# A change to a kernel

A Trainium2 kernel in raw Bass. Each change is traced through the code before it is run; then its result is given, and at the end why.

## The inputs

From the reference program:

~~~python
kernel_name = 'mk_gnn_preln_d2_gnn_r8_d3d61d'
~~~

The reference program's inputs, by name, type and shape:

~~~text
x: float32 [1250, 1024]
src: int32 [20000]
dst: int32 [20000]
edge_weight: float32 [20000]
L0_gnn_wenc: float32 [500, 1024]
L0_gnn_benc: float32 [500]
L0_gnn_wdec: float32 [1024, 500]
L0_gnn_bdec: float32 [1024]
L0_gnn_conv_weight: float32 [500, 500]
L0_gnn_lin_weight: float32 [500, 500]
L1_gnn_W: float32 [1024, 1024]
L1_gnn_b: float32 [1024]
~~~

## The kernel

This version passes the check below. Parts that the changes do not touch are left out, as marked.

~~~python
from contextlib import ExitStack
import concourse.bass as bass
from concourse import mybir
ALU = mybir.AluOpType
ACT = mybir.ActivationFunctionType
AX = mybir.AxisListType.X
F32 = mybir.dt.float32
F32R = mybir.dt.float32r
F16 = mybir.dt.float16
BF16 = mybir.dt.bfloat16
I32 = mybir.dt.int32
N = 1250
E = 20000
DIM = 1024
EMB = 500
PB = 125
NB = 10
FB = 4
KB = 8
NG = 5
GN = 250
# ... lines 22 to 29 left out
HW = NWIN // 2 + 1
# ... lines 31 to 33 left out
GSCALE = 1024.0
MAGIC = 12582912.0
CH = E // PB
NT = 1264
# ... lines 38 to 43 left out
R1 = 5984
RA = R1 + 13120
A_SLOT = 10016
RC = RA + NG * A_SLOT
RH = RC + 25024
H_SLOT = 8000
RW = RH + NG * H_SLOT
RZ = RW + 32000
Z_SLOT = 16000
RN = RZ + 2 * Z_SLOT
RX = RN + 4064
RG = RW + NB * 4096
RB = RG + NB * 4096
REND = 225152
QUART = 8192
UNIT = 2016
RFREE = R1 + 7 * QUART
# ... lines 61 to 65 left out
    def __init__(self, sem, events, by=1):
        self.sem = sem
        self.by = by
        self.events = list(events)
        self.values = {e: (i + 1) * by for i, e in enumerate(self.events)}
        self.n = 0
    def at(self, *event):
        return self.sem, self.values[event]
    def up(self, *event):
        assert self.events[self.n] == event, (self.events[self.n], event)
        self.n += 1
        return self.sem, self.by
class Steps:
    def __init__(self, sem):
        self.sem = sem
        self.n = 0
    def up(self):
        self.n += 1
        return self.sem, 1
    def now(self):
        return self.sem, self.n
def f32(ap):
    return ap.bitcast(F32)
def build(nc, x, src, dst, ew, dst_s, sd_rows, w_rows, wenc, benc, conv, lin, wdec, W, b, out):
    ctx = ExitStack()
    def sem(name):
        return ctx.enter_context(nc.semaphore(name))
    def signal(name, events, by=1):
        return Signal(sem(name), events, by)
    def at(name, offset, shape, dt):
        return nc.alloc_sbuf_tensor_at(name, shape, dt, offset=SBUF0 + offset)
# ... lines 97 to 115 left out
    stats = small("stats", [128, NB, 2, 6], F32, 4)
    mv = small("mv", [128, NB, 2], F32, 4)
    col = {name: small(name, [128, NB], F32, 4) for name in
# ... lines 119 to 135 left out
    CT = at("CT", RH - NB * 2 * NT, [128, NB, NT], F16)
# ... lines 137 to 139 left out
    hlo, hhi = ([h_all[:, g, i] for g in range(NG)] for i in range(2))
# ... lines 141 to 167 left out
    lnlo = at("lnlo", RZ + Z_SLOT, [128, FB, EMB], F32R)
    lnhi = at("lnhi", RZ + Z_SLOT + 8000, [128, FB, EMB], F32R)
    h2hi = at("h2hi", RW, [128, NB, EMB], F32R)
    h2lo = at("h2lo", RW + 20000, [128, NB, EMB], F32R)
# ... lines 172 to 190 stand in the diff
    RQ = RFREE + 3 * UNIT
    raw_at = {"B11": R1, "B22": R1 + QUART, "B12": R1 + 2 * QUART, "B21": R1 + 3 * QUART, "S1": R1 + 4 * QUART,
              "S6": R1 + 5 * QUART, "S7": R1 + 6 * QUART}
    B32 = {name: at(f"{name}_32", o, [128, 4, 512], F32) for name, o in raw_at.items()}
# ... lines 195 to 218 left out
    ps_all = ctx.enter_context(nc.psum_tensor("ps", [128, 8, 512], F32))
    ps = [ps_all[:, i, :] for i in range(8)]
# ... lines 221 to 238 left out
    assert [i for h in hots for i in h] == list(range(NBATCH))
    turn_at = {2: 2, 3: 2, 4: 6, 5: 7, 6: 9, 7: 10, 8: 13, 9: 14}
# ... lines 241 to 247 stand in the diff
    before8 = {item: SEQ[n - 8] if n >= 8 else None for n, item in enumerate(SEQ)}
    def turn_bank(k, h):
        return 5 - h if k in (1, 3, 5) else 6 + h
    AGGS = ((0, 1), (2,), (3, 4))
    agg_of = [p for p, gs in enumerate(AGGS) for _ in gs]
    def agg_bank(p, fo):
        return (p * FB + fo) % 6
    def agg_put(g, fo):
        n0 = GN * (g - AGGS[agg_of[g]][0])
        return ps[agg_bank(agg_of[g], fo)][0:PB, n0:n0 + GN]
    A_CUT = (5, 5, 8, 5, 5)
    def A_part(g, q):
        return slice(A_CUT[g], NB) if q else slice(0, A_CUT[g])
    def A_hi(g, q):
        return Ahi_mid[q][:, :, :] if g == 2 else Ahi[:, g - AGGS[agg_of[g]][0], A_part(g, q), :]
    A_FIRST = [(g, q) for q in (0, 1) for g in AGGS[0]]
# ... lines 264 to 271 stand in the diff
    KC = [(k, c) for k in range(NB) for c in range(2)]
    d_d5 = signal("d_d5", [()], 16)
# ... lines 274 to 281 left out
    d_wd = signal("d_wd", [()], 16)
    d_c = signal("d_c", one(NB + 1), 16)
    d_ct = signal("d_ct", one(NB), 16)
    d_x1 = [signal(f"d_x1_{k}", [("x",), ("away",), ("biased",)], 16) for k in range(NB)]
# ... lines 286 to 311 left out
    def whi_ok(f, h):
        return whi_p.at(f, h) if (f, h) in whi_p.values else whi_a.at(f, 0)
    wlo_ok = signal("wlo_ok", one(FB))
# ... lines 315 to 321 stand in the diff
    parts_ok = signal("parts_ok", [()])
    got_sum = signal("got_sum", [()])
    flag_ok = signal("flag_ok", [()])
    hot_ok = signal("hot_ok", one(NBATCH))
# ... lines 326 to 328 left out
    cvlo_ok = signal("cvlo_ok", one(2))
    lnhi_ok = signal("lnhi_ok", [()])
    lnlo_ok = signal("lnlo_ok", [()])
    conv_done = signal("conv_done", one(NB))
# ... lines 333 to 360 stand in the diff
    glo_v = signal("glo_v", [(NB - 1, c) for c in range(2)])
    u_done = signal("u_done", [e[1:] for e in SEQ if e[0] == "u"])
    u_put = signal("u_put", [e[1:] for e in SEQ if e[0] == "u"])
    bias_ok = signal("bias_ok", one(NB))
# ... lines 365 to 367 left out
    W_SEQ = [e[1:] for e in SEQ if e[0] == "w"]
# ... lines 369 to 391 left out
    vs, As, gs = Steps(sem("vector_step")), Steps(sem("scalar_step")), Steps(sem("general_step"))
    def sync(q):
# ... lines 394 to 434 left out
        for k in range(NB):
            q.wait_ge(*diagC.at(k))
# ... lines 437 to 443 stand in the diff
        q.dma_start(bb[0:PB, :], b.to_broadcast([PB, DIM])).then_inc(*d_bb.up())
        q.wait_ge(*va_ok.at(NB - 1))
# ... lines 446 to 452 left out
        with q.If(general > 0):
            for k in range(NB):
# ... lines 455 to 461 stand in the diff
            q.dma_start(B32[name][:, :, :], W[int(name[1]) - 1, int(name[2]) - 1]).then_inc(*load.up())
        for k in range(NB):
            q.wait_ge(*bias_ok.at(k))
            q.dma_start(x1_d[k], x1[0:PB, k, :]).then_inc(*d_x1[k].up("away"))
# ... lines 466 to 471 left out
        for k in range(NB):
            q.wait_ge(*d_x1[k].at("away"))
            q.dma_start(x1b[0:PB, k, :], x1_d[k]).then_inc(*d_x1[k].up("biased"))
        for u in range(NG):
            for m, half, c in FINAL:
                k, cs = 2 * u + half, slice(512 * c, 512 * c + 512)
# ... lines 478 to 491 left out
    def gpsimd(p):
# ... lines 493 to 508 left out
        for f, h in whi_p.events:
            ks = slice(4 * h, 4 * h + 4)
            p.wait_ge(*d_we[f].at())
            p.tensor_copy(wehi[f][:, ks, :], we32[f][:, ks, :]).then_inc(*whi_p.up(f, h))
# ... lines 513 to 516 left out
        with p.If(general > 0):
# ... lines 518 to 520 left out
            p.iota(gi_d[0:PB, :], [[1, N]], base=0, channel_multiplier=0, allow_small_or_imprecise_dtypes=True
                   ).then_inc(*g_made.up(0))
# ... lines 523 to 540 stand in the diff
            one_of, other, op = {5: ((0, 0), (0, 1), ALU.add), 2: ((1, 0), (1, 1), ALU.add), 1: ((0, 0), (1, 1), ALU.add),
                                 6: ((1, 0), (0, 0), ALU.subtract), 7: ((0, 1), (1, 1), ALU.subtract)}[m]
            if u:
                p.wait_ge(*w_done.at(u - 1, m))
            p.tensor_tensor(S32[m][:, :, :], quarter(u, *one_of), quarter(u, *other), op).then_inc(*S_ok.up(u, m))
        def row_lo(u, m):
            i = {3: 0, 4: 1}.get(m)
            of = S32[m][:, :, :] if i is None else quarter(u, i, i)
            o_ap = Slo[m][:, :, :] if i is None else Ulo[u][:, 4 * i:4 * i + 4, i * PB:i * PB + PB]
            p.wait_ge(*Shi_ok.at(u, m))
            p.tensor_tensor(o_ap, of, f32(Shi[W_SEQ.index((u, m)) % 6][:, :, :]), ALU.subtract).then_inc(*Slo_ok.up(u, m))
# ... lines 552 to 571 left out
    def scalar(a):
# ... lines 573 to 594 left out
        def z_relu(k, h):
            kw = dict(scale=col["rstd"][0:PB, k:k + 1], bias=col["nb"][0:PB, k:k + 1])
            part = xn[k % NXN][0:PB, 512 * h:512 * h + 512]
            a.wait_ge(*norm_ok.at(norm_of[k]))
            a.activation(part, part, ACT.Relu, **kw).then_inc(*relu_a.up(k, h))
# ... lines 600 to 607 left out
        def enc_sigmoid(s):
            g, f = SLOTS[s][1:]
            a.wait_ge(*enc_done.at(g, f))
# ... lines 611 to 618 stand in the diff
            bank = 3 + u % 3
            v = ps[bank][0:PB, 0:500].rearrange("p (w x l a) -> p x a w l", w=WD, x=2, l=WD, a=NB)
            g, d0 = divmod(u * 25, GN)
# ... lines 622 to 625 left out
        def conv_evac_hi(k):
            a.wait_ge(*conv_done.at(k))
            a.activation(h2hi[0:PB, k, :], ps[(NE + k) % 3][0:PB, 0:EMB], ACT.Copy).then_inc(*h2hi_ok.up(k))
# ... lines 629 to 636 left out
        for s, slot in enumerate(SLOTS):
# ... lines 638 to 652 left out
            half = (len(done) + 1) // 2
# ... lines 654 to 681 left out
            if s in (17, 18):
                js = slice(2 * s - 34, 2 * s - 32)
                a.wait_ge(*d_cv.at())
                a.activation(cvhi[:, js, :], cv32[:, js, :], ACT.Copy).then_inc(*cvhi_ok.up(s - 17))
            if s == 19:
                a.wait_ge(*d_lin.at())
                a.activation(lnhi[:, :, :], ln32[:, :, :], ACT.Copy).then_inc(*lnhi_ok.up())
            if slot[0] == "conv":
                conv_evac_hi(slot[1])
        def split_A(g, q):
# ... lines 692 to 694 left out
                a.wait_ge(*conv_done.at(NB - 1))
            if g > 2:
# ... lines 697 to 706 stand in the diff
                a.wait_ge(*deg_a.at(k - 2))
            a.activation(vjunk[0:PB, :], C[0:PB, k, :], ACT.Copy, accum_out=col["deg"][0:PB, k:k + 1]
# ... lines 709 to 711 left out
        for k in range(0, NB, 2):
            degree(k)
# ... lines 714 to 745 stand in the diff
            a.activation(U_all[:, us[0]:us[-1] + 1, k, :],
                         ps[bank8["u", p, k]][:, 0:len(us) * GN].rearrange("p (g n) -> p g n", n=GN), ACT.Copy
                         ).then_inc(*u_put.up(p, k))
        def W_hi(m):
# ... lines 750 to 753 left out
            if ORDER.index(m) < 5:
                for k in range(2 * ORDER.index(m), 2 * ORDER.index(m) + 2):
                    a.wait_ge(*d_x1[k].at("away"))
            a.activation(Bhi[m][:, :, :], B32[B_OF[m]][:, :, :], ACT.Copy).then_inc(*Bhi_ok.up(m))
        def row_hi(u, m):
# ... lines 759 to 761 left out
            if m in (3, 4):
                i = m - 3
                a.wait_ge(*u_put.at(u // 2, KB - 1))
                of = U32[u][:, 4 * i:4 * i + 4, i * PB:i * PB + PB]
            else:
                a.wait_ge(*S_ok.at(u, m))
                of = S32[m][:, :, :]
# ... lines 769 to 789 left out
        for i in range(2):
            cs = slice(256 * i, 256 * i + 256)
            a.wait_ge(*half_ok.at(i))
            a.dma_start(out[k * PB + 120:(k + 1) * PB, cs], x1b[120:PB, k, cs]).then_inc(*d_side.up(i))
    def vector(v):
# ... lines 795 to 816 left out
        def with_eps(c0, c1, scale=1.0):
            return v.tensor_scalar(col["ve"][0:PB, c0:c1], mv[0:PB, c0:c1, 1], scale, EPS, ALU.mult, ALU.add)
        def norm_step(n):
            c0, c1 = NORMS[n]
            cs = slice(c0, c1)
# ... lines 822 to 854 left out
        def z_lo(k, hs=(0, 1)):
            g, i = divmod(k, 2)
            for h in hs:
                o_ap = zlo[g % 2][:, 4 * h:4 * h + 4, i * PB:i * PB + PB]
# ... lines 859 to 896 left out
        def edge_keys():
            src_i = sdw[0:HW, :, 0, :]
            K = [k[0:HW] for k in kf]
# ... lines 900 to 920 left out
            v.tensor_reduce(got[0:HW, :], K[5].rearrange("p a e -> p (a e)"), AX, ALU.add).then_inc(*key_ok.up("got"))
        def edge_weights():
            K = [k[0:HW] for k in kf]
# ... lines 924 to 927 left out
            v.tensor_tensor(K[0], ww[0:HW], kb[0:HW, 2], ALU.subtract).then_inc(*vs.up())
            v.wait_ge(*vs.now())
            v.tensor_copy(kb[0:HW, 3], K[0]).then_inc(*vs.up())
            v.wait_ge(*vs.now())
# ... lines 932 to 939 stand in the diff
        norm_stats(1)
        norm_step(0)
# ... lines 942 to 1001 left out
        with v.If(general > 0):
# ... lines 1003 to 1022 left out
            for k in range(NB):
# ... lines 1024 to 1048 left out
                for half in range(2):
# ... lines 1050 to 1053 left out
                    v.tensor_copy(g_clt[0:PB, 5 * half:5 * half + 5, :], view[:, 0:5, :]).then_inc(*g_take.up(k, f"turn{half}"))
# ... lines 1055 to 1062 left out
            last_lo()
        def split_A(g, q):
# ... lines 1065 to 1074 stand in the diff
            v.wait_ge(*diagC.at(k))
            v.tensor_reduce(col["deg"][0:PB, k:k + 1], C[0:PB, k, :], AX, ALU.add).then_inc(*deg_v.up(k))
        y, t, t2, deg = (col[name][0:PB, :] for name in ("ry", "rt", "rt2", "dr"))
        v.wait_ge(*deg_a.at(NB - 2))
        v.wait_ge(*deg_v.at(NB - 1))
        v.tensor_tensor(deg, col["deg"][0:PB, :], col["degx"][0:PB, :], ALU.add).then_inc(*dr_ok.up())
        v.wait_ge(*sq_ok.at())
        v.reciprocal(y, col["sq"][0:PB, :]).then_inc(*vs.up())
        v.wait_ge(*vs.now())
        v.tensor_tensor(t, y, y, ALU.mult).then_inc(*vs.up())
        v.wait_ge(*vs.now())
        v.tensor_tensor(t2, t, deg, ALU.mult).then_inc(*vs.up())
        v.wait_ge(*vs.now())
        v.tensor_scalar(t, t2, -0.5, 1.5, ALU.mult, ALU.add).then_inc(*vs.up())
        v.wait_ge(*vs.now())
        v.tensor_tensor(col["dinv"][0:PB, :], t, y, ALU.mult).then_inc(*dinv_ok.up())
# ... lines 1091 to 1100 stand in the diff
                for k in range(3 * fo, min(NB, 3 * fo + 3)):
                    if k:
# ... lines 1103 to 1112 stand in the diff
            v.tensor_scalar(col["dr"][0:PB, :], col["dinv"][0:PB, :], GSCALE, None, ALU.mult).then_inc(*gs.up())
            for j in range(3):
                v.wait_ge(*gs.now())
                ins = v.tensor_copy(dq[0:PB, :, j], col["dr"][0:PB, :])
                if j < 2:
                    ins.then_inc(*gs.up())
                    v.wait_ge(*gs.now())
                    v.tensor_tensor(col["dr"][0:PB, :], col["dr"][0:PB, :], dq[0:PB, :, j], ALU.subtract).then_inc(*gs.up())
# ... lines 1121 to 1126 left out
            v.tensor_scalar(col["vx"][0:PB, :], col["dr"][0:PB, :], 1.0 / GSCALE, None, ALU.mult).then_inc(*gs.up())
            v.wait_ge(*gs.now())
        v.wait_ge(*va_ok.at(NB - 1))
        v.tensor_tensor(col["vx"][0:PB, :], col["va"][0:PB, :], col["vx"][0:PB, :], ALU.add).then_inc(*vs.up())
# ... lines 1131 to 1149 stand in the diff
            if n == 1:
                v.tensor_tensor(t, y, y, ALU.mult).then_inc(*vs.up())
            if n == 2:
                v.tensor_tensor(t2, t, var, ALU.mult).then_inc(*vs.up())
            if n == 3:
                v.tensor_scalar(t, t2, -0.5, 1.5, ALU.mult, ALU.add).then_inc(*vs.up())
# ... lines 1156 to 1193 stand in the diff
        v.wait_ge(*dsc_ready)
        for k in range(NB):
            v.wait_ge(*(glo_p.at(k, 1) if k < NB - 1 else glo_v.at(k, 1)))
            v.scalar_tensor_tensor(x1[0:PB, k, :], bb[0:PB, :], col["vb"][0:PB, k:k + 1], x1[0:PB, k, :], ALU.mult, ALU.add
                                   ).then_inc(*bias_ok.up(k))
        v.tensor_scalar(col["dr"][0:PB, :], col["dsc"][0:PB, :], -1.0, None, ALU.mult).then_inc(*vs.up())
        minus_ready = vs.now()
        def W_sum(m, o, one_of, other, op):
            v.tensor_tensor(B32[o][:, :, :], B32[one_of][:, :, :], B32[other][:, :, :], op).then_inc(*Bsum_ok.up(m))
# ... lines 1203 to 1241 left out
    def tensor(t):
        def mm(o_ap, lhsT, rhs, start, stop):
            return t.matmul(o_ap, lhsT, rhs, start=start, stop=stop)
# ... lines 1245 to 1268 left out
        def enc(s, ws):
            g, f = SLOTS[s][1:]
            i = g % 2
            o_ap = slot_bank(s)[0:PB, 0:GN]
# ... lines 1273 to 1325 left out
        def conv_block(s, ws):
# ... lines 1327 to 1332 left out
            for j in range(FB):
                L, H = hlo[g][0:PB, j, n0:n0 + PB], hhi[g][0:PB, j, n0:n0 + PB]
# ... lines 1335 to 1348 left out
        def adj_window(w):
# ... lines 1350 to 1357 left out
            S, bank = s_hot[r][:, q, :, g], ps[3 + u % 3]
# ... lines 1359 to 1407 left out
        def count_again():
# ... lines 1409 to 1412 left out
            for k in range(NB):
# ... lines 1414 to 1433 left out
                for half in range(2):
# ... lines 1435 to 1437 left out
                    ins.then_inc(*g_sums.up(k, f"turn{half}"))
        def agg_sums(step, fo):
            n = len(AGGS[step])
            return ps[agg_bank(step, fo)][0:PB, 0:n * GN].rearrange("p (g n) -> p g n", n=GN)
# ... lines 1442 to 1448 stand in the diff
                t.wait_ge(*A_put.at(NU - 1))
            o_ap, fs = agg_sums(step, fo), slice(fo * PB, fo * PB + PB)
# ... lines 1451 to 1453 left out
            for j in range(FB):
                H, L = h_all[0:PB, gs, 1, j, :], h_all[0:PB, gs, 0, j, :]
# ... lines 1456 to 1460 left out
        def agg_edges(step, fo):
            o_ap, fs = agg_sums(step, fo), slice(fo * PB, fo * PB + PB)
            g0, last = AGGS[step][0], AGGS[step][-1]
            for k in range(NB):
                hi, lo = h2hi[0:PB, k, fs], h2lo[0:PB, k, fs]
                H = Ahi_mid[k // 8][0:PB, k % 8:k % 8 + 1, :] if step == 1 else Ahi[0:PB, :, k, :]
                L = A_lo[0:PB, g0:last + 1, k * GN:(k + 1) * GN]
# ... lines 1468 to 1481 left out
        def degrees_extra():
            t.wait_ge(*g_dq.at())
            for k in range(NB):
                i = k % 2
                t.wait_ge(*clt_in[i].at("v", k))
                for d in range(NB):
# ... lines 1488 to 1518 stand in the diff
        def u_mm(k, bank, p, d):
            us = PAIRS[p]
            o_ap, ct = bank[:, 0:len(us) * GN], CT[0:PB, d, us[0] * GN:(us[-1] + 1) * GN]
            ks = slice(k * 128, (k + 1) * 128)
# ... lines 1523 to 1525 left out
            if p == 0:
                t.wait_ge(*(glo_p.at(d, 1) if d < NB - 1 else glo_v.at(d, 1)))
# ... lines 1528 to 1540 left out
        def u_group(p, extra):
# ... lines 1542 to 1552 left out
            for k in range(KB):
                bank = bank_of(("u", p, k))
# ... lines 1555 to 1559 left out
        def w_product(u, m):
            o_ap = bank_of(("w", u, m))[0:PB, 0:512]
            H = Shi[W_SEQ.index((u, m)) % 6]
            i = {3: 0, 4: 1}.get(m)
            L = Slo[m] if i is None else Ulo[u][:, 4 * i:4 * i + 4, i * PB:i * PB + PB]
# ... lines 1565 to 1577 left out
        def last_product(u, m):
            H, L = Shi[W_SEQ.index((u, m)) % 6], Slo[m]
# ... lines 1580 to 1584 left out
            for i, done in enumerate((half_done, w_done)):
                cs, bank = slice(256 * i, 256 * i + 256), banks[i]
# ... lines 1587 to 1629 left out
def _layout(x, src, dst, edge_weight, L0_gnn_wenc, L0_gnn_benc, L0_gnn_wdec, L0_gnn_bdec, L0_gnn_conv_weight,
            L0_gnn_lin_weight, L1_gnn_W, L1_gnn_b):
    import numpy as np
    x, src, dst, ew, wenc, benc, wdec, bdec, conv, lin, W, b = (np.asarray(a) for a in (
# ... lines 1634 to 1642 left out
    wd = np.zeros((128, FB, DIM), wdec.dtype)
    wd[:PB] = wdec.T.reshape(FB, PB, DIM).transpose(1, 0, 2)
    wd[PB, 0] = bdec
    laid = {
# ... lines 1647 to 1650 left out
        "w_rows": windows(ew, 0),
        "wenc": wenc.reshape(FB, PB, KB, 128).transpose(0, 3, 2, 1),
# ... lines 1653 to 1659 stand in the diff
    return {name: np.ascontiguousarray(laid[name]) for name in _INS}
def kernel(**inputs):
# ... lines 1662 to 1673 left out
~~~

## The check

Each version is built for the chip and then run in the instruction-level simulator with its race detector on. The run must end, and the outputs must be finite and agree with the reference within bounds. A version can fail by a data race, a semaphore race, a deadlock, NaN or inf, wrong values, a read of memory that it has not written, or a refusal by the build. The simulator fills memory that was never written with NaN and refuses most reads of bytes that still belong to an earlier tile.

## Change 1, to the kernel above

~~~diff
--- before.py
+++ after.py
@@ -172,19 +172,27 @@
     Ahi = at("Ahi", RX, [128, 2, NB, GN], F32R)
     Ahi_mid = [at("Ahi_mid_0", RZ + 8000, [128, 8, GN], F32R), at("Ahi_mid_1", RN, [128, 2, GN], F32R)]
     assert RN + 2000 <= RX
-    oulo = [at("oulo_0", R1, [128, FB, GN], F32R)] + hlo[:NG - 1]
-    ouhi = [at("ouhi_0", R1 + 4000, [128, FB, GN], F32R)] + hhi[:NG - 1]
-    wd32 = at("wd32", RA, [128, FB, DIM], F32)
-    wdlo = at("wdlo", RA, [128, FB, DIM], F32R)
-    wdhi = [at(f"wdhi_{j}", o, [128, DIM], F32R) for j, o in enumerate(
-        [RA + 16384 + j * 4096 for j in range(3)] + [RH + 4 * H_SLOT])]
-    assert 16384 + 3 * 4096 <= 3 * A_SLOT
+    ou = [at(f"ou_{g}", RH + g * H_SLOT, [128, FB, GN], F32) for g in range(NG)]
+    oulo = [at(f"oulo_{g}", RH + g * H_SLOT, [128, FB, GN], F32R) for g in range(NG)]
+    oS = [at(f"oS_{g}", RH + g * H_SLOT + 4000, [128, 4, 2, PB], F32) for g in range(NG)]
+    oSlo = [at(f"oSlo_{g}", RH + g * H_SLOT + 4000, [128, 4, 2, PB], F32R) for g in range(NG)]
+    ohi = [at(f"ohi_{g}", RG + g * 8192, [128, 7, 2, PB], F32R) for g in range(NG)]
+    V = [at(f"V_{i}", RA + 40960 + i * 2048, [128, 512], F32) for i in range(2)]
+    V5 = [at(f"V5_{i}", RA + 45056 + i * 2048, [128, 512], F32) for i in range(2)]
+    assert RG + 7000 <= RZ + Z_SLOT and RA + 49152 <= RH - NB * 2 * NT
+    wd32 = at("wd32", RA, [128, 4, 2, 512], F32)
+    D_AT = {1: RA, 5: RA + 4096, 2: RA + 8192, 3: RA + 12288, 7: RA + 16384, 6: RA + 20480, 4: RA + 24576}
+    DHI_AT = {1: R1, 2: R1 + 4096, 6: R1 + 8192, 5: RA + 28672, 7: RA + 32768, 3: RA + 36864, 4: RB + 4096}
+    D32 = {1: wd32[:, 0], 5: wd32[:, 1], 2: wd32[:, 2], 3: wd32[:, 3]}
+    D32.update({m: at(f"D32_{m}", D_AT[m], [128, 2, 512], F32)[:, :, :] for m in (7, 6, 4)})
+    Dlo = {m: at(f"Dlo_{m}", o, [128, 2, 512], F32R) for m, o in D_AT.items()}
+    Dhi = {m: at(f"Dhi_{m}", o, [128, 2, 512], F32R) for m, o in DHI_AT.items()}
+    assert RA + 28672 <= RA + 3 * A_SLOT and RA + 40960 <= RFREE and R1 + 12288 <= RA
     x1 = at("x1", RW, [128, NB, DIM], F32)
     ghi = [at(f"ghi_{i}", RG + i * 4096, [128, DIM], F16) for i in range(NB)]
     glo = [at(f"glo_{i}", RG + i * 4096 + 2048, [128, DIM], F16) for i in range(NB)]
     bb = at("bb", RB, [128, DIM], F32)
-    t32o = [RB + 4096, RB + 6144, R1 + 8192, R1 + 10240]
-    t32 = [at(f"t32_{i}", t32o[i], [128, 512], F32) for i in range(4)]
+    t32 = [at(f"t32_{i}", RH + i * 2048, [128, 512], F32) for i in range(3)]
     U_all = at("U_all", RH, [128, NG, KB, GN], F32)
     U_lo = at("U_lo", RH, [128, NG, KB, GN], F32R)
     U32, Ulo = ([a[:, u] for u in range(NG)] for a in (U_all, U_lo))
@@ -241,7 +249,12 @@
     V_SUMS = (0, 1, 2, 4, 7)
     def windows_of(i):
         return range(i * BATCH, min(NWIN, (i + 1) * BATCH))
-    WD_AT = ((0, 1), (2,), (3,), ())
+    D_ORDER = (1, 6, 2, 5, 3, 7, 4)
+    D_OP = {1: 0, 2: 1, 4: 2, 5: 3, 6: 4, 7: 5, 3: 6}
+    D_BANKS = (7, 0, 1, 6, 2, 3, 4, 5)
+    D_READ = {1: "V", 6: "V", 2: "x11b", 5: "V5", 3: "x12", 7: "x22", 4: "x21b"}
+    def op_part(m):
+        return 0 if D_OP[m] < 2 else min(D_OP[m], 3) - 1
     PAIRS = ((0, 1), (2, 3), (4,))
     SEQ = [("u", p, k) for p in range(len(PAIRS)) for k in range(KB)] + [("w", u, m) for u in range(NG) for m in ORDER]
     bank8 = {item: (2 + n) % 8 for n, item in enumerate(SEQ)}
@@ -264,8 +277,16 @@
     AGG = [(p, fo, gs, [(2, fo)] if p == 0 and fo < 2 else
             [(g, fo) for g in AGGS[2]] if p == 1 and fo < 2 else [])
            for p, gs in enumerate(AGGS) for fo in range(FB)]
-    def dec_bank(k, c):
-        return (2 * k + c) % 6
+    def dec_bank(g, m):
+        return D_BANKS[(7 * g + D_ORDER.index(m)) % 8]
+    def op_view(g, i, quarters, sums):
+        return (quarters[g][0:PB, 0:FB, 0:PB], quarters[g][0:PB, 2:FB, PB:2 * PB], sums[g][0:PB])[i]
+    def op_of(g, i):
+        return op_view(g, i, ou, oS)
+    def op_low(g, i):
+        return op_view(g, i, oulo, oSlo)
+    def op_high(g, i):
+        return (ohi[g][0:PB, 0:2].rearrange("p a j n -> p (a j) n"), ohi[g][0:PB, 2], ohi[g][0:PB, 3:7])[i]
     def one(n):
         return [(i,) for i in range(n)]
     GF = [(g, f) for g in range(NG) for f in range(FB)]
@@ -315,7 +336,6 @@
     enc_done = signal("enc_done", GF)
     hhi_ok = signal("hhi_ok", GF)
     hlo_ok = signal("hlo_ok", GF)
-    one_row = signal("one_row", one(4))
     key_ok = signal("key_ok", [("s",), ("key",), ("got",), ("w",)])
     key_turn = signal("key_turn", one(2))
     edge_ok = signal("edge_ok", [()])
@@ -333,28 +353,38 @@
     h2hi_ok = signal("h2hi_ok", one(NB))
     h2lo_ok = signal("h2lo_ok", one(NB))
     settled = signal("settled", [()])
-    one_row0 = signal("one_row0", [()])
     diagC = signal("diagC", one(NB))
     A_PARTS = [(g, q) for gs in AGGS for q in (0, 1) for g in gs]
     ahi_ok = signal("ahi_ok", A_PARTS)
     alo_ok = signal("alo_ok", A_PARTS)
     agg_done = signal("agg_done", [(p, fo) for p in range(len(AGGS)) for fo in range(FB)])
     OU_PARTS = [(g, fo) for gs in AGGS for fo in range(FB) for g in gs]
-    ouhi_ok = signal("ouhi_ok", OU_PARTS)
-    oulo_ok = signal("oulo_ok", OU_PARTS)
+    ou_ok = signal("ou_ok", OU_PARTS)
+    oS_ok = signal("oS_ok", one(NG))
+    ones_ok = signal("ones_ok", one(NG))
+    OP_PARTS = [(g, i) for g in range(NG) for i in range(3)]
+    ohi_ok = signal("ohi_ok", OP_PARTS)
+    olo_v = signal("olo_v", OP_PARTS[:9])
+    olo_p = signal("olo_p", OP_PARTS[9:])
+    ps_step = Steps(sem("pool_step"))
     deg_a = signal("deg_a", [(k,) for k in range(0, NB, 2)])
     deg_v = signal("deg_v", [(k,) for k in range(1, NB, 2)])
     dr_ok = signal("dr_ok", [()])
     sq_ok = signal("sq_ok", [()])
     dinv_ok = signal("dinv_ok", [()])
     va_ok = signal("va_ok", one(NB))
-    wdhi_ok = signal("wdhi_ok", one(FB))
-    wdlo_ok = signal("wdlo_ok", one(FB))
-    dec_done = signal("dec_done", KC)
-    x1_ok = signal("x1_ok", KC)
-    ve_ok = signal("ve_ok", one(NB))
-    sqk_ok = signal("sqk_ok", one(NB))
-    nb2_ok = signal("nb2_ok", one(NB))
+    dsum_ok = signal("dsum_ok", [(7,), (5,), (6,), (4,)])
+    dhi_ok = signal("dhi_ok", [(1,), (2,), (6,), (5,), (3,), (7,), (4,)])
+    dlo_v = signal("dlo_v", [(1,), (2,), (6,), (3,), (7,), (4,)])
+    dlo_p = signal("dlo_p", [(5,)])
+    GM = [(g, m) for g in range(NG) for m in D_ORDER]
+    dec_done = signal("dec_done", GM)
+    add_ok = signal("add_ok", [(g, what) for g in range(NG) for what in ("x11a", "V", "x11b", "V5", "x12", "x21a", "x22", "x21b")])
+    kept_ok = signal("kept_ok", one(NG))
+    side_ok = signal("side_ok", [(g, what) for g in range(NG) for what in ("x21", "x12", "x22")])
+    ve_ok = signal("ve_ok", one(NG))
+    sqk_ok = signal("sqk_ok", one(NG))
+    nb2_ok = signal("nb2_ok", one(NG))
     ghi_ok = signal("ghi_ok", one(NB))
     t32_ok = signal("t32_ok", KC)
     glo_p = signal("glo_p", [(k, c) for k in range(NB - 1) for c in range(2)])
@@ -437,7 +467,7 @@
             q.dma_start(c_d.ap()[k * PB:(k + 1) * PB, :], C[0:PB, k, :]).then_inc(*d_c.up(k))
         q.dma_start(c_d.ap()[N:NT + 1, :], C[0:NT + 1 - N, 0, :]).then_inc(*d_c.up(NB))
         q.wait_ge(*agg_done.at(0, FB - 1))
-        q.dma_start(wd32[:, :, :], wdec).then_inc(*d_wd.up())
+        q.dma_start(wd32[:, :, :, :], wdec).then_inc(*d_wd.up())
         q.wait_ge(*agg_done.at(len(AGGS) - 1, FB - 1))
         for k in range(NB):
             q.dma_start(x1[:, k, :], x[k]).then_inc(*d_x1[k].up("x"))
@@ -455,7 +485,7 @@
                 if k >= 2:
                     q.wait_ge(*clt_used.at("v", k - 2))
                 load_clt(k % 2, "v", k)
-        q.wait_ge(*dec_done.at(NB - 1, 1))
+        q.wait_ge(*dec_done.at(NG - 1, D_ORDER[-1]))
         q.wait_ge(*glo_p.at(NB - 2, 1))
         q.wait_ge(*glo_v.at(NB - 1, 1))
         for name, load in d_B.items():
@@ -523,18 +553,82 @@
             p.memset(gz[0:PB, :], 0.0).then_inc(*g_made.up(1))
         p.wait_ge(*win_done.at(NWIN - 1))
         p.wait_ge(*settled.at())
-        p.memset(f32(ouhi[0][:, 0, :]), 1.0).then_inc(*one_row0.up())
         p.wait_ge(*A_put.at(NU - 1))
         p.wait_ge(*made_v.at("loops"))
         for k in range(NB):
             d_ap = C[0:PB, k, k * PB:(k + 1) * PB]
             p.tensor_tensor(d_ap, d_ap, loops[0:PB, 0:PB], ALU.add).then_inc(*diagC.up(k))
-        for k in range(NB - 1):
+        def op_sums(g):
+            A11, A12, A21, A22 = (ou[g][0:PB, 2 * j:2 * j + 2, i * PB:i * PB + PB] for i in range(2) for j in range(2))
+            S1, S2, S3, S4 = (oS[g][0:PB, i] for i in range(4))
+            p.wait_ge(*ou_ok.at(g, FB - 1))
+            p.tensor_tensor(S1, A21, A22, ALU.add).then_inc(*ps_step.up())
+            first = ps_step.now()
+            p.tensor_tensor(S3, A11, A21, ALU.subtract)
+            p.wait_ge(*first)
+            p.tensor_tensor(S2, S1, A11, ALU.subtract).then_inc(*ps_step.up())
+            p.wait_ge(*ps_step.now())
+            p.tensor_tensor(S4, A12, S2, ALU.subtract).then_inc(*oS_ok.up(g))
+        def op_ones(g):
+            p.memset(f32(ohi[g][:, 0, 0, :]), 1.0)
+            p.memset(f32(ohi[g][:, 3, 0, :]), 1.0).then_inc(*ones_ok.up(g))
+        def op_lo(g, i):
+            p.wait_ge(*ohi_ok.at(g, i))
+            p.tensor_tensor(op_low(g, i), op_of(g, i), f32(op_high(g, i)), ALU.subtract).then_inc(*olo_p.up(g, i))
+        def wd_sum(m, one_of, other):
+            p.tensor_tensor(D32[m][0:PB + 1], one_of[0:PB + 1], other[0:PB + 1], ALU.subtract).then_inc(*dsum_ok.up(m))
+        def wd_lo(m):
+            p.wait_ge(*dhi_ok.at(m))
+            p.tensor_tensor(Dlo[m][0:PB + 1], D32[m][0:PB + 1], f32(Dhi[m][0:PB + 1]), ALU.subtract).then_inc(*dlo_p.up(m))
+        def gather_lo(k):
             for c in range(2):
                 p.wait_ge(*t32_ok.at(k, c))
                 cs = slice(512 * c, 512 * c + 512)
-                p.tensor_tensor(glo[k][0:PB, cs], t32[(2 * k + c) % 4][0:PB, :], ghi[k][0:PB, cs], ALU.subtract
+                p.tensor_tensor(glo[k][0:PB, cs], t32[(2 * k + c) % 3][0:PB, :], ghi[k][0:PB, cs], ALU.subtract
                                 ).then_inc(*glo_p.up(k, c))
+        op_sums(0)
+        op_sums(1)
+        p.wait_ge(*agg_done.at(1, FB - 1))
+        op_ones(0)
+        p.wait_ge(*d_wd.at())
+        B11, B12, B21, B22 = (wd32[:, i] for i in range(4))
+        wd_sum(7, B22, B12)
+        p.wait_ge(*dsum_ok.at(7))
+        wd_sum(5, B12, B11)
+        p.wait_ge(*dsum_ok.at(5))
+        wd_sum(6, B22, D32[5])
+        p.wait_ge(*dsum_ok.at(6))
+        wd_sum(4, B21, D32[6])
+        op_sums(2)
+        p.wait_ge(*agg_done.at(2, 0))
+        op_ones(1)
+        op_ones(2)
+        p.wait_ge(*agg_done.at(2, FB - 1))
+        op_ones(3)
+        op_ones(4)
+        wd_lo(5)
+        def side_add(g, what, of, after):
+            k, c = 2 * g + int(what[1]) - 1, int(what[2]) - 1
+            r = x1[0:PB, k, 512 * c:512 * c + 512]
+            p.wait_ge(*add_ok.at(g, after))
+            if what == "x21":
+                p.wait_ge(*d_x1[k].at("x"))
+            p.tensor_tensor(r, r, of[g % 2][0:PB, :], ALU.add).then_inc(*side_ok.up(g, what))
+        for g in range(NG):
+            side_add(g, "x21", V, "V")
+            if g < 2:
+                op_sums(g + 3)
+            else:
+                gather_lo((0, 2, 4)[g - 2])
+            side_add(g, "x12", V5, "x12")
+            side_add(g, "x22", V5, "x22")
+            if g < 2:
+                for i in range(3):
+                    op_lo(g + 3, i)
+            elif g < NG - 1:
+                gather_lo((1, 3)[g - 2])
+        for k in range(5, NB - 1):
+            gather_lo(k)
         def quarter(u, i, j):
             return U32[u][:, 4 * j:4 * j + 4, i * PB:i * PB + PB]
         def row_sum(u, m):
@@ -611,8 +705,6 @@
             if s == 0:
                 a.wait_ge(*d_be.at())
             a.activation(h32[g][0:PB, f, :], ps[s % 3][0:PB, 0:GN], ACT.Sigmoid, bias=benc_t[0:PB, f:f + 1])
-            if f == 0 and g < NG - 1:
-                a.wait_ge(*one_row.at(g))
             a.activation(hhi[g][0:PB, f, :], ps[s % 3][0:PB, 0:GN], ACT.Sigmoid, bias=benc_t[0:PB, f:f + 1]
                          ).then_inc(*hhi_ok.up(g, f))
         def adj_evac(u):
@@ -697,10 +789,27 @@
                 a.wait_ge(*agg_done.at(0, FB - 1))
             a.activation(A_hi(g, q)[0:PB], A32[g][0:PB, A_part(g, q), :], ACT.Copy).then_inc(*ahi_ok.up(g, q))
         def agg_evac(g, fo):
-            if (g, fo) == (0, 0):
-                a.wait_ge(*one_row0.at())
             a.wait_ge(*agg_done.at(agg_of[g], fo))
-            a.activation(ouhi[g][0:PB, fo, :], agg_put(g, fo), ACT.Copy).then_inc(*ouhi_ok.up(g, fo))
+            a.activation(ou[g][0:PB, fo, :], agg_put(g, fo), ACT.Copy).then_inc(*ou_ok.up(g, fo))
+        def op_hi(g):
+            a.wait_ge(*ones_ok.at(g))
+            a.wait_ge(*oS_ok.at(g))
+            for i in range(3):
+                a.activation(op_high(g, i), op_of(g, i), ACT.Copy).then_inc(*ohi_ok.up(g, i))
+        def keep_product(g):
+            if g >= 2:
+                a.wait_ge(*side_ok.at(g - 2, "x21"))
+                a.wait_ge(*add_ok.at(g - 2, "V5"))
+            a.wait_ge(*dec_done.at(g, 1))
+            a.activation(V[g % 2][0:PB, :], ps[dec_bank(g, 1)][0:PB, 0:512], ACT.Copy).then_inc(*kept_ok.up(g))
+        def wd_hi(m):
+            if m in (1, 2, 3):
+                a.wait_ge(*d_wd.at())
+            else:
+                a.wait_ge(*dsum_ok.at(m))
+            if m == 1:
+                a.wait_ge(*va_ok.at(NB - 1))
+            a.activation(Dhi[m][0:PB + 1], D32[m][0:PB + 1], ACT.Copy).then_inc(*dhi_ok.up(m))
         def degree(k):
             a.wait_ge(*diagC.at(k))
             if k >= 2:
@@ -714,32 +823,49 @@
         a.wait_ge(*dr_ok.at())
         a.activation(col["sq"][0:PB, :], col["dr"][0:PB, :], ACT.Sqrt).then_inc(*sq_ok.up())
         for step, fo, groups, parts in AGG:
+            if (step, fo) == (2, FB - 1):
+                a.wait_ge(*agg_done.at(step, fo))
+                wd_hi(5)
+                wd_hi(3)
+                keep_product(0)
+                wd_hi(7)
+                wd_hi(4)
             for n in groups:
                 agg_evac(n, fo)
             for part in parts:
                 split_A(*part)
-            if step == 2:
+            if (step, fo) == (1, FB - 1):
+                wd_hi(1)
+                wd_hi(2)
+                op_hi(0)
+            if step == 2 and fo < 2:
                 if fo == 0:
-                    a.wait_ge(*d_wd.at())
-                for j in WD_AT[fo]:
-                    a.activation(wdhi[j][:, :], wd32[:, j, :], ACT.Copy).then_inc(*wdhi_ok.up(j))
-        def norm2_root(k):
-            a.wait_ge(*ve_ok.at(k))
-            a.activation(col["sq"][0:PB, k:k + 1], col["ve"][0:PB, k:k + 1], ACT.Sqrt).then_inc(*sqk_ok.up(k))
+                    wd_hi(6)
+                op_hi(fo + 1)
+        def norm2_root(g):
+            ks = slice(2 * g, 2 * g + 2)
+            a.wait_ge(*ve_ok.at(g))
+            a.activation(col["sq"][0:PB, ks], col["ve"][0:PB, ks], ACT.Sqrt).then_inc(*sqk_ok.up(g))
         def norm2_apply(k):
             kw = dict(scale=col["sc2"][0:PB, k:k + 1], bias=col["nb2"][0:PB, k:k + 1])
-            a.wait_ge(*nb2_ok.at(k))
+            a.wait_ge(*nb2_ok.at(k // 2))
             a.activation(ghi[k][0:PB, :], x1[0:PB, k, :], ACT.Relu, **kw).then_inc(*ghi_ok.up(k))
             for c in range(2):
-                if k >= 2:
-                    a.wait_ge(*glo_p.at(k - 2, c))
-                a.activation(t32[(2 * k + c) % 4][0:PB, :], x1[0:PB, k, 512 * c:512 * c + 512], ACT.Relu, **kw
+                n = 2 * k + c
+                if n >= 3:
+                    a.wait_ge(*glo_p.at(*KC[n - 3]))
+                a.activation(t32[n % 3][0:PB, :], x1[0:PB, k, 512 * c:512 * c + 512], ACT.Relu, **kw
                              ).then_inc(*t32_ok.up(k, c))
-        for k in range(NB):
-            norm2_root(k)
-            if k > 0:
-                norm2_apply(k - 1)
-        norm2_apply(NB - 1)
+        op_hi(3)
+        keep_product(1)
+        for g in range(NG):
+            if g == 1:
+                op_hi(4)
+            norm2_root(g)
+            norm2_apply(2 * g)
+            if g + 2 < NG:
+                keep_product(g + 2)
+            norm2_apply(2 * g + 1)
         def u_evac(p, k):
             us = PAIRS[p]
             a.wait_ge(*u_done.at(p, k))
@@ -932,8 +1058,6 @@
             v.tensor_tensor(K[2], K[0], kb[0:HW, 3], ALU.subtract).then_inc(*vs.up())
             v.wait_ge(*vs.now())
             v.tensor_copy(kb[0:HW, 4], K[2]).then_inc(*key_ok.up("w"))
-        for g in range(NG - 1):
-            v.memset(f32(hhi[g][:, 0, :]), 1.0).then_inc(*one_row.up(g))
         v.wait_ge(*d_d5.at())
         v.tensor_copy(d16[0:5, :], d5[0:5, :]).then_inc(*d16_ok.up())
         norm_stats(0)
@@ -1065,10 +1189,13 @@
             v.wait_ge(*ahi_ok.at(g, q))
             v.tensor_tensor(Alo[g][0:PB, A_part(g, q), :], A32[g][0:PB, A_part(g, q), :], f32(A_hi(g, q)[0:PB]),
                             ALU.subtract).then_inc(*alo_ok.up(g, q))
-        def agg_evac(g, fo):
-            v.wait_ge(*ouhi_ok.at(AGGS[agg_of[g]][-1], fo))
-            v.tensor_tensor(oulo[g][0:PB, fo, :], agg_put(g, fo), f32(ouhi[g][0:PB, fo, :]), ALU.subtract
-                            ).then_inc(*oulo_ok.up(g, fo))
+        def op_lo(g):
+            for i in range(3):
+                v.wait_ge(*ohi_ok.at(g, i))
+                v.tensor_tensor(op_low(g, i), op_of(g, i), f32(op_high(g, i)), ALU.subtract).then_inc(*olo_v.up(g, i))
+        def wd_lo(m):
+            v.wait_ge(*dhi_ok.at(m))
+            v.tensor_tensor(Dlo[m][0:PB + 1], D32[m][0:PB + 1], f32(Dhi[m][0:PB + 1]), ALU.subtract).then_inc(*dlo_v.up(m))
         for part in A_FIRST:
             split_A(*part)
         for k in range(1, NB, 2):
@@ -1091,10 +1218,18 @@
         v.wait_ge(*dinv_ok.at())
         v.tensor_scalar(col["dsc"][0:PB, :], col["dinv"][0:PB, :], 1.0 / GSCALE, None, ALU.mult).then_inc(*vs.up())
         for step, fo, groups, parts in AGG:
-            for n in groups:
-                agg_evac(n, fo)
             for part in parts:
                 split_A(*part)
+            if (step, fo) == (1, FB - 1):
+                v.wait_ge(*dsum_ok.at(5))
+                wd_lo(1)
+                v.wait_ge(*dsum_ok.at(4))
+                wd_lo(2)
+                op_lo(0)
+            if step == 2 and fo < 2:
+                if fo == 0:
+                    wd_lo(6)
+                op_lo(fo + 1)
             if step == 0:
                 if fo == 0:
                     v.wait_ge(*d_drow.at())
@@ -1103,10 +1238,6 @@
                         v.wait_ge(*va_ok.at(k - 1))
                     v.tensor_tensor_reduce(vjunk[0:PB, :], C[0:PB, k, :], dinv_row[0:PB, :], 1.0, 0.0, ALU.mult, ALU.add,
                                            col["va"][0:PB, k:k + 1]).then_inc(*va_ok.up(k))
-            if step == 2:
-                for j in WD_AT[fo]:
-                    v.wait_ge(*wdhi_ok.at(j))
-                    v.tensor_tensor(wdlo[:, j, :], wd32[:, j, :], f32(wdhi[j][:, :]), ALU.subtract).then_inc(*wdlo_ok.up(j))
         dsc_ready = vs.now()
         with v.If(general > 0):
             v.memset(ps[7][0:PB, 0:32], 0.0).then_inc(*gs.up())
@@ -1131,19 +1262,45 @@
         v.wait_ge(*vs.now())
         v.tensor_tensor(col["vb"][0:PB, :], col["vx"][0:PB, :], col["dinv"][0:PB, :], ALU.mult).then_inc(*vs.up())
         vb_ready = vs.now()
-        def residual(k, c):
+        def add_product(g, m, what):
+            k, c = 2 * g + int(what[1]) - 1, int(what[2]) - 1
             r = x1[0:PB, k, 512 * c:512 * c + 512]
-            v.wait_ge(*d_x1[k].at("x"))
-            v.wait_ge(*dec_done.at(k, c))
-            v.tensor_tensor(r, r, ps[dec_bank(k, c)][0:PB, 0:512], ALU.add).then_inc(*x1_ok.up(k, c))
-        def norm2_stats(k, c):
-            v.wait_ge(*x1_ok.at(k, c))
+            if what in ("x11b", "x21b"):
+                v.wait_ge(*add_ok.at(g, what[:3] + "a"))
+            elif what == "x21a":
+                v.wait_ge(*side_ok.at(g, "x21"))
+            else:
+                v.wait_ge(*d_x1[k].at("x"))
+            v.wait_ge(*dec_done.at(g, m))
+            v.tensor_tensor(r, r, ps[dec_bank(g, m)][0:PB, 0:512], ALU.add).then_inc(*add_ok.up(g, what))
+        def shared_sum(g):
+            v.wait_ge(*kept_ok.at(g))
+            v.wait_ge(*dec_done.at(g, 6))
+            v.tensor_tensor(V[g % 2][0:PB, :], V[g % 2][0:PB, :], ps[dec_bank(g, 6)][0:PB, 0:512], ALU.add
+                            ).then_inc(*add_ok.up(g, "V"))
+        def right_sum(g):
+            if g >= 2:
+                v.wait_ge(*side_ok.at(g - 2, "x22"))
+            v.wait_ge(*add_ok.at(g, "V"))
+            v.wait_ge(*dec_done.at(g, 5))
+            v.tensor_tensor(V5[g % 2][0:PB, :], V[g % 2][0:PB, :], ps[dec_bank(g, 5)][0:PB, 0:512], ALU.add
+                            ).then_inc(*add_ok.up(g, "V5"))
+        def norm2_stats(g, half, c):
+            k = 2 * g + half
+            v.wait_ge(*{(0, 0): add_ok.at(g, "x11b"), (1, 0): add_ok.at(g, "x21b"), (0, 1): side_ok.at(g, "x12"),
+                        (1, 1): side_ok.at(g, "x22")}[half, c])
             return v.bn_stats(stats[0:PB, k, c, :], x1[0:PB, k, 512 * c:512 * c + 512])
-        def norm2_step(k, n):
-            ks = slice(k, k + 1)
+        def norm2_var(g):
+            v.wait_ge(*step_done[0])
+            v.bn_aggr(mv[0:PB, 2 * g, :], stats[0:PB, 2 * g].rearrange("p a s -> p (a s)"))
+            v.bn_aggr(mv[0:PB, 2 * g + 1, :], stats[0:PB, 2 * g + 1].rearrange("p a s -> p (a s)")).then_inc(*vs.up())
+            v.wait_ge(*vs.now())
+            with_eps(2 * g, 2 * g + 2).then_inc(*ve_ok.up(g))
+        def norm2_step(g, n):
+            ks = slice(2 * g, 2 * g + 2)
             y, t, t2, var, r, s2 = (col[name][0:PB, ks] for name in ("ry", "rt", "rt2", "ve", "rstd", "sc2"))
             if n == 0:
-                v.wait_ge(*sqk_ok.at(k))
+                v.wait_ge(*sqk_ok.at(g))
                 v.reciprocal(y, col["sq"][0:PB, ks]).then_inc(*vs.up())
             else:
                 v.wait_ge(*step_done[0])
@@ -1156,38 +1313,55 @@
             if n == 4:
                 v.tensor_tensor(r, t, y, ALU.mult).then_inc(*vs.up())
             if n == 5:
-                v.tensor_scalar(s2, r, col["dinv"][0:PB, ks], GSCALE, ALU.mult, ALU.mult).then_inc(*vs.up())
+                v.scalar_tensor_tensor(s2, r, GSCALE, col["dinv"][0:PB, ks], ALU.mult, ALU.mult).then_inc(*vs.up())
             if n == 6:
-                v.scalar_tensor_tensor(col["nb2"][0:PB, ks], mv[0:PB, k, 0:1], -1.0, s2, ALU.mult, ALU.mult
-                                       ).then_inc(*nb2_ok.up(k))
+                v.scalar_tensor_tensor(col["nb2"][0:PB, ks], mv[0:PB, ks, 0], -1.0, s2, ALU.mult, ALU.mult
+                                       ).then_inc(*nb2_ok.up(g))
             step_done[0] = vs.now()
         step_done = [None]
-        for k in range(NB):
-            residual(k, 0)
-            if k:
-                norm2_step(k - 1, 0)
-            residual(k, 1)
-            if k:
-                norm2_step(k - 1, 1)
-            norm2_stats(k, 0)
-            if k:
-                norm2_step(k - 1, 2)
-            norm2_stats(k, 1).then_inc(*vs.up())
-            stat_ready = vs.now()
-            if k:
-                for n in range(3, 7):
-                    norm2_step(k - 1, n)
-            v.wait_ge(*stat_ready)
-            v.bn_aggr(mv[0:PB, k, :], stats[0:PB, k].rearrange("p a s -> p (a s)")).then_inc(*vs.up())
-            v.wait_ge(*vs.now())
-            with_eps(k, k + 1).then_inc(*ve_ok.up(k))
+        def late_stats(g):
+            norm2_stats(g, 1, 0)
+            norm2_stats(g, 0, 1)
+            norm2_stats(g, 1, 1).then_inc(*vs.up())
+            step_done[0] = vs.now()
+        for g in range(NG):
+            add_product(g, 1, "x11a")
+            if g == 0:
+                wd_lo(3)
+            else:
+                norm2_stats(g - 1, 1, 0)
+            shared_sum(g)
+            if g:
+                norm2_stats(g - 1, 0, 1)
+            add_product(g, 2, "x11b")
+            if g == 0:
+                wd_lo(7)
+            else:
+                norm2_stats(g - 1, 1, 1).then_inc(*vs.up())
+                step_done[0] = vs.now()
+            right_sum(g)
+            if g == 0:
+                wd_lo(4)
+            else:
+                norm2_var(g - 1)
+            norm2_stats(g, 0, 0)
+            add_product(g, 3, "x12")
+            for n in range(4 if g else 0):
+                norm2_step(g - 1, n)
+            add_product(g, 7, "x21a")
+            add_product(g, 7, "x22")
+            for n in range(4, 7 if g else 4):
+                norm2_step(g - 1, n)
+            add_product(g, 4, "x21b")
+        late_stats(NG - 1)
+        norm2_var(NG - 1)
         for n in range(7):
-            norm2_step(NB - 1, n)
+            norm2_step(NG - 1, n)
         k = NB - 1
         for c in range(2):
             cs = slice(512 * c, 512 * c + 512)
             v.wait_ge(*t32_ok.at(k, c))
-            v.tensor_tensor(glo[k][0:PB, cs], t32[(2 * k + c) % 4][0:PB, :], ghi[k][0:PB, cs], ALU.subtract
+            v.tensor_tensor(glo[k][0:PB, cs], t32[(2 * k + c) % 3][0:PB, :], ghi[k][0:PB, cs], ALU.subtract
                             ).then_inc(*glo_v.up(k, c))
         v.wait_ge(*d_bb.at())
         v.wait_ge(*vb_ready)
@@ -1442,7 +1616,7 @@
         def agg_lin(step, fo):
             n = step * FB + fo
             if n >= 6:
-                t.wait_ge(*oulo_ok.at(AGGS[(n - 6) // FB][-1], (n - 6) % FB))
+                t.wait_ge(*ou_ok.at(AGGS[(n - 6) // FB][-1], (n - 6) % FB))
             elif n < 3:
                 t.wait_ge(*h2lo_ok.at(7 + n))
             else:
@@ -1488,31 +1662,40 @@
                     ins = mm(ps[7][0:PB, 3 * k:3 * k + 3], clt[i][0:PB, d, :], dq[0:PB, d, :], d == 0, d == NB - 1)
                 ins.then_inc(*clt_used.up("v", k))
         def decode():
-            for k in range(NB):
-                for c in range(2):
-                    m = 2 * k + c
-                    t.wait_ge(*(x1_ok.at(*KC[m - 6]) if m >= 6 else oulo_ok.at(*((2, m + 2) if m < 2 else (NG - 1, m - 2)))))
-                    g, i = divmod(k, 2)
-                    ns, cs = slice(i * PB, i * PB + PB), slice(512 * c, 512 * c + 512)
-                    o_ap = ps[dec_bank(k, c)][0:PB, 0:512]
-                    for j in range(FB):
-                        K = PB + 1 if j == 0 else PB
-                        H, L = ouhi[g][0:K, j, ns], oulo[g][0:PB, j, ns]
-                        if m == 0:
-                            t.wait_ge(*wdhi_ok.at(j))
-                        if c == 0 and i == 0:
-                            t.wait_ge(*oulo_ok.at(g, j))
-                        mm(o_ap, H, wdhi[j][0:K, cs], j == 0, False)
-                        if m == 0:
-                            t.wait_ge(*wdlo_ok.at(j))
-                        mm(o_ap, H, wdlo[0:K, j, cs], False, False)
-                        ins = mm(o_ap, L, wdhi[j][0:PB, cs], False, j == FB - 1)
-                    ins.then_inc(*dec_done.up(k, c))
+            for g in range(NG):
+                for m in D_ORDER:
+                    n = 7 * g + D_ORDER.index(m)
+                    if n >= 8:
+                        g0, i0 = divmod(n - 8, 7)
+                        t.wait_ge(*add_ok.at(g0, D_READ[D_ORDER[i0]]))
+                    elif n == 0:
+                        t.wait_ge(*ou_ok.at(2, FB - 1))
+                    elif n in (4, 7):
+                        t.wait_ge(*ou_ok.at(NG - 1, FB - 2 if n == 4 else FB - 1))
+                    o_ap = ps[dec_bank(g, m)][0:PB, 0:512]
+                    op, i = D_OP[m], op_part(m)
+                    q0, i0 = (0 if op == 0 else 2), (PB if op == 2 else 0)
+                    t.wait_ge(*ohi_ok.at(g, i))
+                    if g == 0:
+                        t.wait_ge(*dhi_ok.at(m))
+                    for j in range(2):
+                        K = PB + 1 if m in (1, 5) and j == 0 else PB
+                        mm(o_ap, ohi[g][0:K, op, j, :], Dhi[m][0:K, j, :], j == 0, False)
+                    t.wait_ge(*(olo_v if g < 3 else olo_p).at(g, i))
+                    for j in range(2):
+                        L = oulo[g][0:PB, q0 + j, i0:i0 + PB] if op < 3 else oSlo[g][0:PB, op - 3, j, :]
+                        mm(o_ap, L, Dhi[m][0:PB, j, :], False, False)
+                    if g == 0:
+                        t.wait_ge(*(dlo_v if (m,) in dlo_v.values else dlo_p).at(m))
+                    for j in range(2):
+                        K = PB + 1 if m in (1, 5) and j == 0 else PB
+                        ins = mm(o_ap, ohi[g][0:K, op, j, :], Dlo[m][0:K, j, :], False, j == 1)
+                    ins.then_inc(*dec_done.up(g, m))
         def bank_of(item):
             b4, bank = before8[item], bank8[item]
             if b4 is None:
-                if bank < 6:
-                    t.wait_ge(*x1_ok.at(*KC[18 + bank if bank < 2 else 12 + bank]))
+                g0, i0 = divmod(max(n for n in range(7 * NG) if D_BANKS[n % 8] == bank), 7)
+                t.wait_ge(*add_ok.at(g0, D_READ[D_ORDER[i0]]))
             else:
                 t.wait_ge(*(u_put.at(*b4[1:]) if b4[0] == "u" else last_term(*b4[1:])))
             return ps[bank]
@@ -1653,7 +1836,7 @@
         "benc": benc.reshape(FB, PB).T,
         "conv": pad_rows(conv.reshape(FB, PB, EMB).transpose(1, 0, 2), 0),
         "lin": pad_rows(lin.T.reshape(FB, PB, EMB).transpose(1, 0, 2), 0),
-        "wdec": wd,
+        "wdec": wd.reshape(128, 2, 2, 2, 512).transpose(0, 1, 3, 2, 4).reshape(128, 4, 2, 512),
         "W": W.T.reshape(2, 4, 128, 2, 512).transpose(0, 3, 2, 1, 4),
         "b": b.reshape(1, DIM),
     }
~~~

### Trace

1. The hunks in order.
   - Buffers: `ou`, `oS` and their F32R aliases in the `h` slots at RH. `ohi` at RG + g*8192. `V`, `V5` at RA + 40960 and up. `D32`/`Dlo` at RA, `Dhi` at R1, RA + 28672 and RB + 4096. `t32` falls from 4 slots to 3, now at RH.
   - Tables: `D_ORDER`, `D_OP`, `D_BANKS`, `D_READ`, `dec_bank(g, m)`, `op_view`.
   - Signals: `one_row`, `one_row0`, `wdhi_ok`, `x1_ok` and others go; `ou_ok`, `oS_ok`, `ones_ok`, `ohi_ok`, `olo_v`, `olo_p`, `dsum_ok`, `dhi_ok`, `add_ok`, `kept_ok`, `side_ok` come.
   - Sync queue: the `wd32` load gets four dims; the wait before the B loads is `dec_done.at(NG - 1, 4)`.
   - GpSimd: operand sums, ones rows, weight differences, `side_add`, `gather_lo`.
   - ScalarE: `op_hi`, `keep_product`, `wd_hi`, `norm2_apply` over 3 `t32` slots.
   - VectorE: `op_lo`, `wd_lo`, product adds, norm steps for two blocks at a time.
   - TensorE: seven products per group, and bank reuse through `add_ok`.
   - Host: `wdec` rearranged to [128, 4, 2, 512].

2. Is the algebra right? The sums are S1 = A21+A22, S2 = S1-A11, S3 = A11-A21, S4 = A12-S2. The weights are D5 = B12-B11, D6 = B22-D5, D7 = B22-B12, D4 = B21-D6. Then x11 = P1+P2, V = P1+P6, V5 = V+P5, x12 = V5+P3, x21 = V+P7+P4, x22 = V5+P7. That is the seven-product form. The bias row enters only m 1 (b1) and m 5 (b2-b1), so the left columns get b1 and the right ones b2. The host transpose yields B11, B12, B21, B22 in that order. Closed.

3. Do the in-place low parts destroy a weight too early? `Dlo[1]` covers B11, and VectorE first waits `dsum_ok.at(5)`, the last GpSimd reader of B11. `Dlo[2]` covers B21 after `dsum_ok.at(4)`. D7 is formed before D5 replaces B12, with a wait between. Every high copy comes first through `dhi_ok`. Closed.

4. Does new data land on live bytes? RH = 94208, RW = 134208, RG = 175168.
   - `ohi_0` (175168 to 182168) lies in `Ahi_mid_0`; `op_ones(0)` follows `agg_done.at(1, FB - 1)`.
   - `ohi_1` and `ohi_2` cover `lnlo`/`lnhi`; their memsets follow `agg_done.at(2, 0)`. The aggregate call order is left out, so whether every linear part is over then cannot be read here. The earlier `oulo[4]` on `hlo[3]` needed that same order for step 2.
   - `ohi_3` and `ohi_4` reach `Ahi` at 202272 and come after `agg_done.at(2, FB - 1)`.
   - `V` ends at RA + 45056 and `V5` at RA + 49152 = 68256, below `CT` at 68928; both are first written after aggregation ends.
   - `ghi[2g]` and `ghi[2g+1]` cover `ohi[g]`, and are written only after `nb2_ok.at(g)`, which follows all seven products of g.
   - `t32` lies on `ou_0`/`oS_0` and is guarded by `nb2_ok.at(0)`.

   No printed overlap is open.

5. Are the decode banks reused safely? Items 0 to 7 use banks 7, 0, 1, 6, 2, 3, 4, 5. Item 8, (1, 6), takes bank 7, held by (0, 1), and waits `add_ok.at(0, "V")`. That bank is read by `x11a`, earlier on VectorE, and by `keep_product(0)`, whose `kept_ok` the V sum awaits. Item 14, (2, 1), takes bank 4 of item 6 and waits `x21b` of group 0. Item 4 waits `ou_ok.at(4, 2)` for banks 2 to 4, item 7 `ou_ok.at(4, 3)` for bank 5. Good. The general branch's use of bank 7 is mostly left out.

6. Does the start of the decode make progress? ScalarE at (2, 3) runs `wd_hi(5)`, `wd_hi(3)`, `keep_product(0)`. Product (0, 1) needs `ohi_ok` (0, 0), `olo_v` (0, 0), `dhi`/`dlo` 1 and `ou_ok` (2, 3), all supplied earlier. VectorE then does `x11a`, `wd_lo(3)`, V, `x11b`, `wd_lo(7)`, V5, `wd_lo(4)`, in the order of the `add_ok` and `dlo_v` events. GpSimd trip g = 0 does `x21`, `op_sums(3)` after ScalarE's late evacuation, `x12`, `x22`, then `op_lo(3, i)`. ScalarE's `op_hi(3)` needs `oS_ok.at(3)`, met. This stretch advances.

7. What does ScalarE do next? After `op_hi(3)` and `keep_product(1)` its loop begins. Trip g = 0: `norm2_root(0)`, `norm2_apply(0)`, `keep_product(2)`, `norm2_apply(1)`. Only at the head of trip g = 1 comes `if g == 1: op_hi(4)`. Inside `norm2_apply(k)` the lines are `n = 2 * k + c` and `if n >= 3: a.wait_ge(*glo_p.at(*KC[n - 3]))`. For k = 0, n is 0 and 1: no wait. For k = 1, c = 0, n = 2: no wait. For k = 1, c = 1, n = 3: it waits `glo_p.at(0, 0)`, value 1.

8. Who raises `glo_p` to 1? Only `gather_lo(0)` on GpSimd. In its loop, `gather_lo((0, 2, 4)[g - 2])` first runs at g = 2, giving k = 0. Before that, trip g = 1 ends with `for i in range(3): op_lo(g + 3, i)`, that is `op_lo(4, 0)`, whose first line is `p.wait_ge(*ohi_ok.at(g, i))`. In `OP_PARTS`, (4, 0) is the thirteenth event, so the value needed is 13.

9. Can `ohi_ok` reach 13 earlier? Its only increments are in ScalarE's `op_hi`. The calls before the loop are `op_hi(0)`, `op_hi(1)`, `op_hi(2)`, `op_hi(3)`: 12. The thirteenth is in `op_hi(4)`, placed behind `norm2_apply(1)`. Could ScalarE pass over that wait? The Trainium skill's tensor-engine page gives ScalarE and GpSimd strict FIFO queues, and the waits sit in each stream's program order. So ScalarE waits for `glo_p` >= 1, GpSimd waits for `ohi_ok` >= 13, and each increment is behind the other's wait.

10. Does another route break the ring? The calls for `k in range(5, NB - 1)` come later still, and `glo_v` is another semaphore, for block 9. VectorE and TensorE write neither count. TensorE could itself not pass group 4 without `olo_p`. The ring does not depend on timing or data: 3 slots of `t32` put the first reuse at n = 3, inside trip g = 0.

11. Forecast. The arithmetic, in-place writes and bank reuse hold on the printed lines, and the memory overlaps lean on a partly hidden aggregate order. The certain fault is the two-engine cycle of steps 7 to 9, met on every schedule after ScalarE has written `t32` slot 2. The run should stop there with no output completed.

Verdict before the run: it deadlocks (chance of passing: 3 in 100).

### Result

The version failed with a data race.

~~~text
PsumBankConflict: PSUM bank conflict (core 0): DVE READ(ps) and the earlier Activation READ(ps) both use PSUM bank 7, partitions 0-31, and nothing orders them: the earlier instruction is Activation instruction #256 and engine DVE is only synchronized with Activation instructions through #251.
Prior Instruction I-1323 : ACT Activation wait:S[dec_done]>=1 out=[dt.float32@V_0_173_set:[[512, 125], [1, 512]]] in=[dt.float32@ps_set+3584:[[4096, 125], [1, 512]], 0, 1, 0] func=ActivationFunctionType.Copy  update:S[kept_ok]++1
Current Instruction I-2888 : DVE TensorTensor wait:S[dec_done]>=1 out=[dt.float32@x1_195_set:[[10240, 125], [1, 512]]] in=[dt.float32@x1_195_set:[[10240, 125], [1, 512]], dt.float32@ps_set+3584:[[4096, 125], [1, 512]]] op=AluOpType.add  update:S[add_ok]++1
~~~

## Trying a fix

The current VectorE add x11a and the prior ScalarE copy into V_0 both read PSUM bank 7: dec_bank(0, 1) is 7, offset 3584 = 7*512. Each waits only for dec_done >= 1, so they may overlap; VectorE is synchronized through ScalarE #251, not copy #256. keep_product brought the second reader, while shared_sum awaits kept_ok only after x11a. Every group repeats this. The reads need an order: add_product can await kept_ok.at(g) for x11a, after a copy that never needs this group's VectorE adds. Beneath it lies the ring of steps 7 to 9: ScalarE waits for glo_p >= 1 before op_hi(4), and GpSimd for ohi_ok >= 13 before gather_lo(0). Running op_hi(4) at the head of trip 0 breaks it.

~~~diff
--- before.py
+++ after.py
@@ -860,5 +860,5 @@
         keep_product(1)
         for g in range(NG):
-            if g == 1:
+            if g == 0:
                 op_hi(4)
             norm2_root(g)
@@ -1272,4 +1272,6 @@
             else:
                 v.wait_ge(*d_x1[k].at("x"))
+            if what == "x11a":
+                v.wait_ge(*kept_ok.at(g))
             v.wait_ge(*dec_done.at(g, m))
             v.tensor_tensor(r, r, ps[dec_bank(g, m)][0:PB, 0:512], ALU.add).then_inc(*add_ok.up(g, what))
~~~

Each V copy now ends before x11a reads its bank. The copy of group g needs VectorE only through trip g - 1, so no new ring appears. The earlier op_hi(4) needs oS_ok.at(4), which follows add_ok.at(1, "V") and needs no norm result; GpSimd can then reach gather_lo(0). The later t32 waits also resolve when walked through. The risk is a memory overlap or ordering fault in left-out lines that the first race hid. Chance of passing: 77 in 100.

The patched version passed the check.

The run confirms the two hunks together, not on a chip; neither ran alone, and no run showed the ring. The patch cures the fault: `x11a` follows the copy that reads its bank. Given up are `x11a` running ahead of that copy and `norm2_root(0)`, `norm2_apply(0)`, `keep_product(2)` and the start of `norm2_apply(1)` running ahead of `op_hi(4)`. The `kept_ok` wait in `shared_sum` is now redundant. Beside `dec_done`, `x11a` also waits for the load of `x`, which does not order it after the copy.

## Why change 1 failed

The rule comes from the message and the Trainium skill's PSUM page: two engines may not be in one bank and quadrant together, reads included. In the earlier kernel, `residual` was the printed reader of a decode bank, on VectorE alone.

The hidden fault has its own rule: two in-order streams deadlock when each wait stands ahead of the increment that the other stream needs.

A chip can go wrong where the two reads overlap: that page measured ScalarE-read against VectorE-read as raising `PSUM_COLLISION`, with mostly wrong data.

The trace in hindsight. Step 5 went wrong. It wrote that the bank "is read by `x11a`, earlier on VectorE, and by `keep_product(0)`, whose `kept_ok` the V sum awaits", and closed with "Good". It tested only TensorE's reuse of the bank, as if two reads needed no order between them; the PSUM page counts reads against reads.

Step 11's "bank reuse hold" repeats that error, and its forecast that the run would stop at the cycle, like the verdict of a deadlock, missed the conflict that comes first. Step 4 omits that `ohi_2` ends at 198552, 344 bytes into `Ahi_mid_1`; its memset also comes after GpSimd's wait for `agg_done.at(1, FB - 1)`, so that overlap is closed.

The cycle of steps 7 to 9 stands on the code. The conflict ended the run before it, so the run does not show it. The patched version lacks it: `op_hi(4)` is issued at the head of trip g = 0, ahead of `norm2_root(0)` and of the first `t32` wait.

To carry over. When a change gives one bank and quadrant of PSUM two readers on different engines, check that one is ordered after the other, directly or through another engine, not only that the next matmul waits for both; a shared wait on the producer orders neither read.
